# A change to a kernel

A Trainium2 kernel in raw Bass. Each change is traced through the code before it is run; then its result is given, and at the end why.

## The inputs

From the reference program:

~~~python
kernel_name = 'mk_vit_tower_d1_tok_img256_r4_b56edf'
~~~

The reference program's inputs, by name, type and shape:

~~~text
x: float32 [8, 64, 128, 64]
L0_tok_W: float32 [64, 1152]
L0_attn_w_qkv: float32 [64, 1536]
L0_attn_w_out: float32 [512, 64]
L0_attn_b_out: float32 [64]
L0_ffn_router_w1: float32 [64, 32]
L0_ffn_router_b1: float32 [32]
L0_ffn_router_w2: float32 [32, 6]
L0_ffn_router_b2: float32 [6]
L0_ffn_expert_w1: float32 [6, 64, 64]
L0_ffn_expert_b1: float32 [6, 64]
L0_ffn_expert_w2: float32 [6, 64, 64]
L0_ffn_expert_b2: float32 [6, 64]
L0_ffn_expert_w3: float32 [6, 64, 64]
L0_ffn_expert_b3: float32 [6, 64]
~~~

## The kernel

This version passes the check below. Parts that the changes do not touch are left out, as marked.

~~~python
from contextlib import ExitStack
import numpy as np
import concourse.bass as bass
from concourse import mybir
F32 = mybir.dt.float32
F32R = mybir.dt.float32r
ALU = mybir.AluOpType
ACT = mybir.ActivationFunctionType
AX = mybir.AxisListType
B, C, T, V = 8, 64, 128, 64
PATCH, STRIDE = 16, 8
NP = (T + STRIDE - PATCH) // STRIDE + 1
FREQ = PATCH // 2 + 1
D = 64
TOK = V * NP
P = 128
NT = TOK // P
CH = 512
NK = CH // P
H = 8
E = 6
PAIRS = E // 2
UNITS = PAIRS * 2
RH = 32
EPS = 1e-5
CG = 4
FOLD_K = CG * 2 * FREQ
WROWS = 32
FOLD_PARTS = (("fold", PATCH * CG), ("wfold", C // CG * D))
FIRST_PARTS = (("ident", P), ("wkv", 2 * H * D))
HEADS_PARTS = (("wqT", 4 * D), ("wo", 4 * D))
REST_PARTS = (("w1", E * D), ("w2", PAIRS * P), ("w3", PAIRS * D), ("rw1", P), ("b_out", D),
              ("b1", PAIRS), ("b2", PAIRS), ("rb1", 1), ("rw2", E), ("rb2", E),
              ("b3", D), ("sel", PAIRS * P), ("lower", E * E), ("halves", 2))
def width(parts):
    return sum(w for _, w in parts)
def columns(parts, name):
    start = 0
    for part, w in parts:
        if part == name:
            return slice(start, start + w)
        start += w
class Count:
    def __init__(self, register, scale, offset):
        self.register, self.scale, self.offset = register, scale, offset
    def __add__(self, n):
        return Count(self.register, self.scale, self.offset + n)
    def __sub__(self, n):
        return self + -n
    def __mul__(self, n):
        return Count(self.register, self.scale * n, self.offset * n)
    __rmul__ = __mul__
def value(n):
    return n.register * n.scale + n.offset if isinstance(n, Count) else n
def drain(i):
    return not isinstance(i, Count) and i >= B - 1
def last_step(i):
    return not isinstance(i, Count) and i == B
def constants():
    t, f = np.arange(PATCH), np.arange(FREQ)
    angle = 2 * np.pi * ((f[:, None] * t[None, :]) % PATCH) / PATCH
    dft = np.concatenate([np.cos(angle), -np.sin(angle)]) / np.sqrt(PATCH)
    dft[np.abs(dft) < 1e-12] = 0
    fold = np.zeros((CG, 2 * FREQ, PATCH, CG))
    for g in range(CG):
        fold[g, :, :, g] = dft
    sel = np.zeros((2, WROWS, PAIRS, 2, 64))
# ... lines 68 to 71 left out
    halves = np.zeros((2, WROWS, 2))
# ... lines 73 to 82 left out
def build(nc, x, fold_in, first_in, heads_in, rest_in, out):
    with ExitStack() as ctx:
        def sb(name, shape, dt=F32):
            return ctx.enter_context(nc.sbuf_tensor(name, shape, dt))
        def sem(name):
            return ctx.enter_context(nc.semaphore(name))
        bank = [ctx.enter_context(nc.psum_tensor(f"bank{n}", [P, CH], F32)) for n in range(8)]
# ... lines 90 to 93 left out
        fturn_ps = rh_ps = [bank[4], bank[3]]
        f_ps = bank[5:8]
        z3_ps = bank[7]
        def z2_ps(u, i):
            return bank[0] if drain(i) and u % 2 else bank[5]
        def wb_ps(u, i):
            if last_step(i):
                return (bank[6], bank[1], bank[4], bank[2], bank[0], bank[5])[u]
            return bank[1] if drain(i) and u % 2 else bank[6]
        def outturn_ps(i):
            return bank[3] if last_step(i) else bank[2] if drain(i) else bank[6]
        fold_all = sb("fold_all", [FOLD_K, width(FOLD_PARTS)])
        first_all = sb("first_all", [P, width(FIRST_PARTS)])
        heads_all = sb("heads_all", [P, width(HEADS_PARTS)])
# ... lines 108 to 111 left out
        ident_sb = first_all[:, columns(FIRST_PARTS, "ident")]
        wkv = first_all[:, columns(FIRST_PARTS, "wkv")].rearrange("p (h d) -> p h d", d=D)
# ... lines 114 to 129 left out
        tap = sb("tap", [P, 2, 4, D])
# ... lines 131 to 133 left out
        wkvT = sb("wkvT", [P, 2, 4, D])
# ... lines 135 to 145 left out
        xt_first = sb("xt_first", [P, NP + 1, 4, V])
        xt = sb("xt", [P, NP + 1, 4, V])
# ... lines 148 to 175 left out
        before = sb("before", [P, NT, E, E])
# ... lines 177 to 179 left out
        hid1 = [sb(f"hid1_{u}", [P, CH]) for u in range(UNITS)]
# ... lines 181 to 189 left out
        taps_dram = nc.dram_tensor("taps_dram", [PATCH, C, D], F32, kind="Internal").ap()
        fold_loaded = sem("fold_loaded")
        first_loaded = sem("first_loaded")
# ... lines 193 to 197 left out
        taps_loaded = sem("taps_loaded")
        prep = sem("prep")
        prep_turned = sem("prep_turned")
        prep_act = sem("prep_act")
        prep_mul = sem("prep_mul")
        x_loaded = sem("x_loaded")
        tok_done = sem("tok_done")
        hT_ready = sem("hT_ready")
        h_turned = sem("h_turned")
# ... lines 207 to 233 left out
        rh_ready = sem("rh_ready")
# ... lines 235 to 243 left out
        hid2_ready = sem("hid2_ready")
        hidw_ready = sem("hidw_ready")
# ... lines 246 to 250 left out
        LN_VAR = NT + 5
        LN_NORMED = NT + 9
        LN_STEPS = LN_NORMED + 2
        ROUTE_STEPS = 20
        def wait(eng, s, count):
            if isinstance(count, Count) or count > 0:
                eng.wait_ge(s, value(count))
        def steps(eng, step):
            step(-2, True, False, False, False)
            step(-1, True, True, False, False)
            step(0, True, True, True, False)
            step(1, True, True, True, True)
            with eng.Fori(0, B - 4) as n:
                step(Count(n, 1, 2), True, True, True, True)
            step(B - 2, False, True, True, True)
            step(B - 1, False, False, True, True)
            step(B, False, False, False, True)
        def patches_of(b):
            return xt_first if not isinstance(b, Count) and b == 0 else xt
        def group(tile):
            return (tile % NK) * 2 + tile // NK
        block = ctx.enter_context(nc.Block())
        @block.sync
        def _(sp):
            def load_x(b):
                xt = patches_of(b)
                b = value(b)
                for j in range(2):
                    src = x[b, :, :, :].rearrange("c (m q) v -> c m (q v)", q=STRIDE)
                    sp.dma_start(xt[64 * j:64 * j + 64, 0:NP].rearrange("c m s v -> c m (s v)"),
                                 src[:, :, 4 * j * V:(4 * j + 4) * V]).then_inc(x_loaded, 16)
                    sp.dma_start(xt[64 * j:64 * j + 64, NP],
                                 x[b, :, T - 1, :].unsqueeze(1).broadcast_to([C, 4, V])
                                 ).then_inc(x_loaded, 16)
            sp.dma_start(fold_all[:, :], fold_in).then_inc(fold_loaded, 16)
            load_x(0)
            sp.wait_ge(taps_copied, 1)
            rows = PATCH * CG
            for n in range(2):
                sp.dma_start(taps_dram.rearrange("t (g n c) o -> n (t g) (c o)", g=CG, n=2)[n],
                             taps_sb[n * rows:(n + 1) * rows, :]).then_inc(taps_stored, 16)
            sp.wait_ge(taps_stored, 32)
            for j in range(2):
                for half in range(2):
                    first = half * STRIDE + 4 * j
                    sp.dma_start(tap[64 * j:64 * j + 64, half],
                                 taps_dram[first:first + 4].rearrange("s c o -> c s o")
                                 ).then_inc(taps_loaded, 16)
            sp.dma_start(heads_all[:, :], heads_in).then_inc(heads_loaded, 16)
            sp.dma_start(rest_all[:, :], rest_in).then_inc(rest_loaded, 16)
            load_x(1)
            def step(i, do_t, do_a, do_b, do_c, more=True):
                if do_t and do_a and more:
                    sp.wait_ge(tok_done, value(i + 3))
                    load_x(i + 3)
                if do_c:
                    sp.wait_ge(out_ready, value(i))
                    for a in range(2):
                        dst = out[value(i - 1)].rearrange("(v c a k) o -> a v c (k o)", c=2, a=2, k=NK)
                        sp.dma_start(dst[a], out_sb[64 * a:64 * a + 64].rearrange(
                            "v c k o -> v c (k o)")).then_inc(out_stored, 16)
            step(-2, True, False, False, False)
            step(-1, True, True, False, False)
            step(0, True, True, True, False)
            step(1, True, True, True, True)
            with sp.Fori(0, B - 5) as n:
                step(Count(n, 1, 2), True, True, True, True)
            step(B - 3, True, True, True, True, more=False)
            step(B - 2, False, True, True, True)
            step(B - 1, False, False, True, True)
            step(B, False, False, False, True)
            sp.wait_ge(out_stored, 2 * 16 * B)
        @block.tensor
        def _(pe):
# ... lines 325 to 327 left out
                last = pe.matmul(f_ps[0][n * rows:(n + 1) * rows, :], fold_sb[:, :],
                                 wfold_sb[:, n * CH:(n + 1) * CH], start=True, stop=True)
            last.then_inc(taps_mul, 1)
            pe.wait_ge(prep, 3)
            for kv in range(2):
                for q in range(4):
                    last = pe.transpose(f_ps[2][:, (kv * 4 + q) * D:(kv * 4 + q + 1) * D],
                                        wkv[0:D, kv * H + 2 * q:kv * H + 2 * q + 2, :],
                                        ident_sb[0:D, 0:D])
            last.then_inc(prep_turned, 1)
            pe.wait_ge(taps_loaded, 64)
            def head_products():
                pe.wait_ge(heads_loaded, 16)
                pe.wait_ge(prep_act, 1)
                for h in range(H):
                    r = slice(64 * (h % 2), 64 * (h % 2) + 64)
                    last = pe.matmul(bank[4][r, (h // 2) * D:(h // 2 + 1) * D], wkvT[r, 0, h // 2, :],
                                     wqT_sb[r, h // 2, :], start=True, stop=True)
                last.then_inc(prep_mul, 1)
                for h in range(H):
                    r = slice(64 * (h % 2), 64 * (h % 2) + 64)
                    for copy in range(2):
                        col = (h // 2) * D
                        last = pe.matmul(bank[5 + h % 2][64 * copy:64 * copy + 64, col:col + D],
                                         wkvT[r, 1, h // 2, :], wo_sb[r, h // 2, :],
                                         start=True, stop=True)
                last.then_inc(prep_mul, 1)
            def tokens(b, part):
                if part == 0:
                    pe.wait_ge(x_loaded, value(64 * b + 64))
                for n in (2 * part, 2 * part + 1):
                    half, s = n // 4, n % 4
                    for c in range(2):
                        last = pe.matmul(tok_ps[64 * c:64 * c + 64, :], tap[:, half, s, :],
                                         patches_of(b)[:, 8 * c + half:8 * c + half + 8, s, :],
                                         start=(n == 0), stop=(n == 7))
                if part == 3:
                    last.then_inc(tok_done, 1)
            def scaled_products(b):
                pe.wait_ge(moment_copied, value(b + 1))
                pe.wait_ge(squared, value(2 * NT * b + 2 * NT))
                for h in range(H):
                    last = pe.matmul(u_ps[64 * (h % 2):64 * (h % 2) + 64, (h // 2) * D:(h // 2 + 1) * D],
                                     moment[:, h * D:(h + 1) * D], vo[:, h % 2, h // 2, :],
                                     start=True, stop=True)
                last.then_inc(u_done, 1)
            def gate_matrix(b):
                pe.wait_ge(u_copied, value(b + 1))
                for q in range(4):
                    last = pe.matmul(g_ps[:, 0:D], qkT[:, q].rearrange("p c i -> p (c i)"),
                                     u_sb[:, q, :], start=(q == 0), stop=(q == 3))
                last.then_inc(g_done, 1)
            def attention(b):
                pe.wait_ge(g_split, value(2 * b + 2))
                for n in range(NT):
                    for g in (g_h, g_l):
                        last = pe.matmul(y_ps[:, group(n) * D:(group(n) + 1) * D],
                                         xnT[:, n * P:(n + 1) * P], g[:, :],
                                         start=(g is g_h), stop=(g is g_l))
                last.then_inc(y_done, 1)
            def step(i, do_t, do_a, do_b, do_c):
                t, a, b, c = i + 2, i + 1, i, i - 1
                def turn_h():
                    pe.wait_ge(hT_ready, value(a + 1))
                    wait(pe, squared, 2 * NT * a)
                    for k in range(NK):
                        last = pe.transpose(hturn_ps[:, k * P:(k + 1) * P], hT[:, k * P:(k + 1) * P],
                                            ident_sb[:, :])
                    last.then_inc(h_turned, 1)
                def turn_weights():
                    if not isinstance(c, Count) and c in (0, B - 1):
                        pe.wait_ge(route, ROUTE_STEPS * (c + 1))
                    for k in range(NK):
                        last = pe.transpose(wturn_ps[0:2 * WROWS, k * P:(k + 1) * P],
                                            wsplit[:, 2 * k:2 * k + 2, :].bitcast(F32), ident_sb[:, :])
                    last.then_inc(w_turned, 1)
                def first(u, c=c):
                    pair, ch = u // 2, u % 2
                    if u == 0:
                        wait(pe, hid2_ready, UNITS * c)
                    elif u == 1 and drain(i) and c == b:
                        pe.wait_ge(hidw_ready, UNITS * c)
                    elif u == 1:
                        wait(pe, out_ready, c)
                    elif u == 2:
                        wait(pe, outT_ready, c)
                    else:
                        pe.wait_ge(hid1_ready, value(UNITS * c + u - 2))
                    for w in (w1_h, w1_l):
                        last = pe.matmul(f_ps[u % 3][:, :], w[:, pair * P:(pair + 1) * P],
                                         fT[:, ch * CH:(ch + 1) * CH],
                                         start=(w is w1_h), stop=(w is w1_l))
                    last.then_inc(z1_done, 1)
                def second(u, c=c):
                    if u < 2:
                        pe.wait_ge(hid1_ready, value(UNITS * c + 4))
                    if drain(i):
                        pe.wait_ge(hid2_ready, UNITS * c + max(u - 1, 0))
                    elif u > 0:
                        pe.wait_ge(hid2_ready, value(UNITS * c + u))
                    pe.matmul(z2_ps(u, i)[:, :], w2_sb[:, u // 2, :], hid1[u][:, :],
                              start=True, stop=True).then_inc(z2_done, 1)
                def spread(u):
                    pair, ch = u // 2, u % 2
                    if u == 0:
                        pe.wait_ge(hid1_ready, value(UNITS * c + 5))
                        pe.wait_ge(wT_ready, value(c + 1))
                    elif not last_step(i):
                        pe.wait_ge(hidw_ready, value(UNITS * c + (u - 1 if drain(i) else u)))
                    elif u == 3:
                        pe.wait_ge(out_ready, c)
                    elif u == 4:
                        pe.wait_ge(hid2_ready, UNITS * B)
                    r = slice(WROWS * ch, WROWS * ch + 2 * E)
                    pe.matmul(wb_ps(u, i)[:, :], sel_r[r, pair * P:(pair + 1) * P], wT[r, :],
                              start=True, stop=True).then_inc(wb_done, 1)
                def third(pair):
                    if pair == 0:
                        pe.matmul(z3_ps[:, :], b3_st[:, :], wT[:, :], start=True, stop=False)
                    pe.wait_ge(hidw_ready, value(UNITS * c + 2 * pair + 2))
                    for ch in range(2):
                        pe.matmul(z3_ps[64 * ch:64 * ch + 64, :], w3_sb[:, pair, :],
                                  hidw[(2 * pair + ch) % 4][:, :], start=False,
                                  stop=(pair == PAIRS - 1)).then_inc(z3_done, 1)
                def turn_out():
                    pe.wait_ge(outT_ready, value(c + 1))
                    if drain(i):
                        pe.wait_ge(h2_ready, B)
                    for k in range(NK):
                        last = pe.transpose(outturn_ps(i)[:, k * P:(k + 1) * P], outT[:, k * P:(k + 1) * P],
                                            ident_sb[:, :])
                    last.then_inc(out_turned, 1)
                def turn_f():
                    pe.wait_ge(lnb, value(LN_STEPS * b + LN_STEPS))
                    if do_c:
                        pe.wait_ge(wT_ready, value(c + 1))
                    else:
                        pe.wait_ge(hT_ready, b + 3)
                    for ch in range(2):
                        for k in range(NK):
                            last = pe.transpose(fturn_ps[ch][:, k * P:(k + 1) * P],
                                                f_split[:, group(ch * NK + k), :].bitcast(F32),
                                                ident_sb[:, :])
                        last.then_inc(f_turned, 1)
                def router_hidden():
                    pe.wait_ge(fT_ready, value(2 * b + 2))
                    for ch in range(2):
                        for w in (rw1_h, rw1_l):
                            last = pe.matmul(rh_ps[ch][:, :], w[:, :], fT[:, ch * CH:(ch + 1) * CH],
                                             start=(w is rw1_h), stop=(w is rw1_l))
                        last.then_inc(rh_done, 1)
                def logits():
                    pe.wait_ge(rh_ready, value(2 * b + 2))
                    for n in range(NT):
                        last = pe.matmul(logit_ps[:, group(n) * 8:group(n) * 8 + E],
                                         rhid[:, n * P:(n + 1) * P], rw2_sb[:, :], start=True, stop=True)
                    last.then_inc(logits_done, 1)
                def turn_xn():
                    pe.wait_ge(lna, value(LN_STEPS * a + LN_STEPS))
                    if do_b:
                        pe.wait_ge(u_copied, value(b + 1))
                    for ch in range(2):
                        for k in range(NK):
                            last = pe.transpose(xturn_ps[ch][:, k * P:(k + 1) * P],
                                                xn_split[:, group(ch * NK + k), :].bitcast(F32),
                                                ident_sb[:, :])
                        last.then_inc(xn_turned, 1)
# ... lines 495 to 509 left out
                def moments(n, a=a):
                    if n == 0:
                        if do_b:
                            pe.wait_ge(route, value(ROUTE_STEPS * b + 1))
                    pe.wait_ge(scaled_ready, value(NT * a + n + 2))
                    for tile in (n, n + 1):
                        r = 64 * (tile % 2)
                        pe.matmul(moment_ps[r:r + 64, :], xn[:, group(tile), :], scaled[tile % 4][:, :, :],
                                  start=(n == 0), stop=(n == NT - 2)).then_inc(moment_done, 1)
# ... lines 519 to 521 left out
                    return
                if not do_a and not do_b:
                    turn_weights()
                    second(4)
                    second(5)
                    for u in range(UNITS):
                        spread(u)
                    for pair in range(PAIRS):
                        third(pair)
                    turn_out()
                    return
                if do_a:
                    turn_h()
                if not do_b:
                    head_products()
                    for part in range(4):
                        tokens(t, part)
                    pe.wait_ge(prep, PREP_STEPS)
                if do_b and not do_c:
                    moments(NT - 2, b)
                    tokens(t, 0)
                    pe.wait_ge(prep_act, 4)
                    scaled_products(b)
                    tokens(t, 1)
# ... lines 546 to 576 left out
                if drain(i):
# ... lines 578 to 588 left out
                    second(5)
                    spread(5)
                    third(1)
                    third(2)
                    first(0, b)
                    first(1, b)
                    turn_out()
                    for u in range(2, UNITS):
                        first(u, b)
                    for u in range(4):
                        second(u, b)
                    return
                turn_xn()
                if do_c:
# ... lines 603 to 624 left out
                if do_b:
                    logits()
                    pe.wait_ge(rh_ready, value(2 * b + 2))
                if do_t and do_c:
                    tokens(t, 0)
# ... lines 630 to 653 left out
            steps(pe, step)
        @block.scalar
        def _(act):
            act.dma_start(first_all[:, :], first_in).then_inc(first_loaded, 16)
            act.wait_ge(taps_mul, 1)
            nc.scalar.activation(taps_sb[:, :], f_ps[0][:, :], ACT.Copy).then_inc(taps_copied, 1)
            act.wait_ge(prep_turned, 1)
            nc.scalar.activation(wkvT[:, :, :, :], f_ps[2][:, :].rearrange(
                "p (a q j) -> p a q j", a=2, q=4), ACT.Copy).then_inc(prep_act, 1)
            def copy_heads():
                act.wait_ge(prep_mul, 2)
                nc.scalar.activation(qkT[:, :, :, :], bank[4][:, 0:4 * D].rearrange(
                    "p (q i) -> p q i", q=4).unsqueeze(2).broadcast_to([P, 4, 2, D]), ACT.Copy,
                    scale=1.0 / TOK).then_inc(prep_act, 1)
                for n in range(2):
                    nc.scalar.activation(vo[:, n], bank[5 + n][:, 0:4 * D].rearrange(
                        "p (q o) -> p q o", q=4), ACT.Copy).then_inc(prep_act, 1)
            def step(i, do_t, do_a, do_b, do_c):
                t, a, b, c = i + 2, i + 1, i, i - 1
                def square(n):
                    for half in range(2):
                        m = 2 * n + half
                        act.wait_ge(kv_done, value(2 * NT * a + m + 1))
                        if half == 0:
                            wait(act, reduced, NT * a + n - 3)
                        nc.scalar.activation(squares[n % 4][:, half * H:(half + 1) * H, :],
                                             bank[m % 3][:, :].rearrange("p (h d) -> p h d", d=D),
                                             ACT.Square).then_inc(squared, 1)
                def std(n):
                    act.wait_ge(varred, value(NT * a + n + 2))
                    nc.scalar.activation(stdprod[:, n:n + 2, :], varprod[:, n:n + 2, :],
                                         ACT.Sqrt).then_inc(std_ready, 1)
                def relu1(u, c=c):
                    act.wait_ge(z1_done, value(UNITS * c + u + 1))
                    wait(act, z2_done, UNITS * (c - 1) + u + 1)
                    nc.scalar.activation(hid1[u][:, :], f_ps[u % 3][:, :], ACT.Relu,
                                         bias=b1_sb[:, u // 2:u // 2 + 1]).then_inc(hid1_ready, 1)
                def relu2(u, c=c):
                    act.wait_ge(z2_done, value(UNITS * c + u + 1))
                    wait(act, hidw_ready, UNITS * (c - 1) + u + 1)
                    nc.scalar.activation(hid2[u][:, :], z2_ps(u, i)[:, :], ACT.Relu,
                                         bias=b2_sb[:, u // 2:u // 2 + 1]).then_inc(hid2_ready, 1)
                def keep_h2():
                    wait(act, out_ready, c)
                    nc.scalar.activation(h2_keep[:, :, :], h2[:, :, :], ACT.Copy).then_inc(h2_kept, 1)
                def router_exp(count, dst, src):
                    act.wait_ge(route, value(ROUTE_STEPS * b + count))
                    nc.scalar.activation(rt[dst][:, :, :], rt[src][:, :, :], ACT.Exp).then_inc(route_exp, 1)
                def copy_f():
                    for ch in range(2):
                        act.wait_ge(f_turned, value(2 * b + ch + 1))
                        nc.scalar.activation(fT[:, ch * CH:(ch + 1) * CH], fturn_ps[ch][:, :],
                                             ACT.Copy).then_inc(fT_ready, 1)
                def router_relu():
                    for ch in range(2):
                        act.wait_ge(rh_done, value(2 * b + ch + 1))
                        wait(act, logits_done, b)
                        nc.scalar.activation(rhid[:, ch * CH:(ch + 1) * CH], rh_ps[ch][0:RH, :], ACT.Relu,
                                             bias=rb1_sb[:, 0:1]).then_inc(rh_ready, 1)
                def copy_out():
                    act.wait_ge(z3_done, value(UNITS * c + UNITS))
                    wait(act, out_turned, c)
                    nc.scalar.activation(outT[:, :], z3_ps[:, :], ACT.Copy).then_inc(outT_ready, 1)
                def copy_tokens():
                    act.wait_ge(tok_done, value(t + 1))
                    wait(act, h_turned, t)
                    nc.scalar.activation(hT[:, :].rearrange("p (k a v) -> p a k v", k=NK, a=2),
                                         tok_ps[:, :].rearrange("p (a k v) -> p a k v", k=NK, a=2),
                                         ACT.Copy).then_inc(hT_ready, 1)
                def norm_std(chain, count, st, ready):
                    act.wait_ge(chain, value(count + LN_VAR))
                    nc.scalar.activation(st["std"][:, :], st["var"][:, :], ACT.Sqrt).then_inc(ready, 1)
                if do_a:
                    act.wait_ge(h_turned, value(a + 1))
                    wait(act, bias_added, a)
                    wait(act, lna, LN_STEPS * a)
                    nc.scalar.activation(h_tok[:, :, :], hturn_ps[:, :].rearrange("p (g o) -> p g o", o=D),
                                         ACT.Copy).then_inc(h_ready, 1)
                if do_b and not do_c:
                    norm_std(lna, LN_STEPS * a, lnst["a"], lna_std)
                if do_c:
                    act.wait_ge(w_turned, value(c + 1))
                    wait(act, z3_done, UNITS * c)
                    nc.scalar.activation(wT[:, :], wturn_ps[0:2 * WROWS, :], ACT.Copy).then_inc(wT_ready, 1)
                if do_c and do_b:
                    relu1(0)
                    relu1(1)
                if do_b:
                    act.wait_ge(moment_done, value(NT * b + NT))
                    wait(act, u_done, b)
                    nc.scalar.activation(moment[:, :], moment_ps[:, :], ACT.Copy).then_inc(moment_copied, 1)
                if do_b:
                    act.wait_ge(u_done, value(b + 1))
                    wait(act, g_done, b)
                    nc.scalar.activation(u_sb[:, :, :], u_ps[:, 0:4 * D].rearrange(
                        "p (q o) -> p q o", q=4), ACT.Copy).then_inc(u_copied, 1)
                if do_a and (do_c or not do_b):
                    norm_std(lna, LN_STEPS * a, lnst["a"], lna_std)
                if do_a and not do_b:
                    copy_heads()
                if do_c and not do_b:
                    relu2(4)
                    relu2(5)
                if do_c:
                    keep_h2()
                if do_c and not do_b:
# ... lines 760 to 767 left out
                if drain(i):
# ... lines 769 to 773 left out
                    relu2(3)
                    router_relu()
                    relu2(4)
                    relu2(5)
                    router_exp(3, "exp", "shifted")
                    copy_out()
                    for u in range(3):
                        relu1(u, b)
                    router_exp(14, "exp2", "shifted2")
                    for u in range(3, UNITS):
                        relu1(u, b)
                    for u in range(4):
                        relu2(u, b)
                    return
                for ch in range(2):
                    act.wait_ge(xn_turned, value(2 * a + ch + 1))
                    nc.scalar.activation(xnT[:, ch * CH:(ch + 1) * CH], xturn_ps[ch][:, :],
                                         ACT.Copy).then_inc(xnT_ready, 1)
                if do_b and not do_c:
                    square(0)
# ... lines 794 to 807 left out
                    square(7)
                    router_exp(14, "exp2", "shifted2")
                    std(6)
                    return
                if do_c:
                    relu2(0)
                if do_b:
# ... lines 815 to 851 left out
        def _(pool):
            pool.wait_ge(rest_loaded, 16)
            def step(i, do_t, do_a, do_b, do_c):
                a = i + 1
                if do_a:
                    pool.wait_ge(h_ready, value(a + 1))
                    wait(pool, h2_ready, a)
                    nc.gpsimd.tensor_tensor(h_bias[:, :, :], h_tok[:, :, :],
                                            bout_bc[:, :].unsqueeze(1).broadcast_to([P, NT, D]),
                                            ALU.add).then_inc(bias_added, 1)
                    for n in range(NT):
                        pool.wait_ge(rstd_ready, value((NT * a + 2 * (n // 2) + 2)))
                        wait(pool, moment_done, NT * a + n - 3)
                        nc.gpsimd.tensor_tensor(
                            scaled[n % 4][:, :, :],
                            xn[:, group(n), :].unsqueeze(1).broadcast_to([P, H, D]),
                            rstd_kv[:, n, :].unsqueeze(2).broadcast_to([P, H, D]),
                            ALU.mult).then_inc(scaled_ready, 1)
            steps(pool, step)
        @block.vector
        def _(dve):
            vec = nc.vector
            bcast_d = lambda t: t.unsqueeze(2).broadcast_to([P, NT, D])
            bcast_e = lambda t: t.unsqueeze(2).broadcast_to([P, NT, E])
            vec.memset(zeros[:, :], 0.0).then_inc(prep, 1)
            dve.wait_ge(first_loaded, 16)
            vec.tensor_reduce(wmean[:, :], wkv[:, :, :], AX.X, ALU.add, negate=True).then_inc(prep, 1)
            dve.wait_ge(prep, 2)
            vec.scalar_tensor_tensor(wkv[:, :, :], wmean[:, :].unsqueeze(2).broadcast_to([P, 2 * H, D]),
# ... lines 881 to 927 left out
            def norm(dst, split, st, chain, base, std_sem, std_count):
                dve.wait_ge(std_sem, value(std_count))
                vec.reciprocal(st["rstd"][:, :], st["std"][:, :]).then_inc(chain, 1)
                dve.wait_ge(chain, value(base + NT + 8))
                vec.tensor_tensor(dst[:, :, :], centred[:, :, :], bcast_d(st["rstd"][:, :]),
                                  ALU.mult).then_inc(chain, 1)
                dve.wait_ge(chain, value(base + LN_NORMED))
                vec.tensor_copy(split[:, :, 0:D], dst[:, :, :]).then_inc(chain, 1)
                dve.wait_ge(chain, value(base + LN_NORMED + 1))
                vec.tensor_tensor(split[:, :, D:2 * D], dst[:, :, :], split[:, :, 0:D].bitcast(F32),
                                  ALU.subtract).then_inc(chain, 1)
# ... lines 939 to 941 left out
                def then(ins):
                    ins.then_inc(route, 1)
                    done[0] += 1
                def settle():
                    dve.wait_ge(route, value(base + done[0]))
# ... lines 947 to 954 left out
                    then(vec.tensor_tensor(rt["shifted"][:, :, :], rt["logit"][:, :, :], bcast_e(rs["max"][:, :]),
                                           ALU.subtract))
# ... lines 957 to 1001 left out
            def step(i, do_t, do_a, do_b, do_c):
                a, b, c = i + 1, i, i - 1
                def reduce(n):
                    dve.wait_ge(squared, value(2 * NT * a + 2 * n + 2))
                    vec.tensor_reduce(sumsq[:, n, :], squares[n % 4][:, :, :], AX.X,
                                      ALU.add).then_inc(reduced, 1)
                def vars_of(n):
                    dve.wait_ge(reduced, value(NT * a + n + 2))
                    vec.tensor_scalar(variance[:, n:n + 2, :], sumsq[:, n:n + 2, :], 1.0 / D, EPS,
                                      ALU.mult, ALU.add).then_inc(varred, 1)
                    dve.wait_ge(varred, value(NT * a + n + 1))
                    vec.tensor_tensor(varprod[:, n:n + 2, :], variance[:, n:n + 2, 0:H],
                                      variance[:, n:n + 2, H:2 * H], ALU.mult).then_inc(varred, 1)
                def rstd(n):
                    dve.wait_ge(std_ready, value((NT // 2) * a + n // 2 + 1))
                    vec.reciprocal(rstd_kv[:, n:n + 2, :], stdprod[:, n:n + 2, :]).then_inc(rstd_ready, 2)
                def weigh(u):
                    dve.wait_ge(hid2_ready, value(UNITS * c + u + 1))
                    dve.wait_ge(wb_done, value(UNITS * c + u + 1))
                    wait(dve, z3_done, UNITS * c + u - 3)
                    vec.tensor_tensor(hidw[u % 4][:, :], hid2[u][:, :], wb_ps(u, i)[:, :],
                                      ALU.mult).then_inc(hidw_ready, 1)
                def output():
                    dve.wait_ge(out_turned, value(c + 1))
                    dve.wait_ge(h2_kept, value(c + 1))
                    wait(dve, out_stored, 32 * c)
                    vec.tensor_tensor(out_sb[:, :, :, :].rearrange("p c k o -> p k c o"),
                                      outturn_ps(i)[:, :].rearrange("p (k c o) -> p k c o", k=NK, c=2),
                                      h2_keep[:, :, :].rearrange("p (k c) o -> p k c o", c=2),
                                      ALU.add).then_inc(out_ready, 1)
# ... lines 1032 to 1034 left out
                def split_g():
                    dve.wait_ge(g_done, value(b + 1))
                    wait(dve, y_done, b)
                    vec.tensor_copy(g_h[:, :], g_ps[:, 0:D]).then_inc(g_split, 1)
                    dve.wait_ge(g_split, value(2 * b + 1))
                    vec.tensor_tensor(g_l[:, :], g_ps[:, 0:D], g_h[:, :].bitcast(F32),
                                      ALU.subtract).then_inc(g_split, 1)
                def norm_a():
                    wait(dve, moment_done, NT * a)
                    wait(dve, scaled_ready, NT * a)
                    norm(xn, xn_split, lnst["a"], lna, LN_STEPS * a, lna_std, a + 1)
                def add_attention():
                    dve.wait_ge(y_done, value(b + 1))
                    dve.wait_ge(bias_added, value(b + 1))
                    wait(dve, h2_kept, b)
                    vec.tensor_tensor(h2[:, :, :], y_ps[:, :].rearrange("p (g o) -> p g o", o=D),
                                      h_bias[:, :, :], ALU.add).then_inc(h2_ready, 1)
                    dve.wait_ge(h2_ready, value(b + 1))
                    norm_stats(h2, lnst["b"], lnb, LN_STEPS * b)
                def norm_b():
                    wait(dve, f_turned, 2 * b)
                    norm(f_tok, f_split, lnst["b"], lnb, LN_STEPS * b, lnb_std, b + 1)
                if do_b and not do_c:
# ... lines 1058 to 1071 left out
                    vars_of(4)
                    routing(b, 0)
                    rstd(4)
                    reduce(6)
                    routing(b, 1)
                    reduce(7)
                    vars_of(6)
                    routing(b, 2)
# ... lines 1080 to 1093 left out
                if not do_a:
# ... lines 1095 to 1098 left out
                        routing(b, 0)
                    if do_c:
                        weigh(4)
                        weigh(5)
                    if do_b:
                        routing(b, 1)
                    if do_c:
                        output()
                    if do_b:
                        routing(b, 2)
                    return
                reduce(0)
                if do_c:
                    weigh(2)
# ... lines 1113 to 1142 left out
PREP_STEPS = 17
def kernel(**inputs):
# ... lines 1145 to 1158 left out
    wkv = w_qkv[:, H * D:]
# ... lines 1160 to 1178 left out
    def packed(names, height):
        array = np.zeros((height, width(names)), np.float32)
        for name, _ in names:
            array[:len(parts[name]), columns(names, name)] = parts[name]
        return array
# ... lines 1184 to 1187 left out
    for name, array in laid.items():
        array = np.ascontiguousarray(array)
        arrays[f"in_{name}"] = array
        args.append(nc.dram_tensor(f"in_{name}", array.shape, F32, kind="ExternalInput").ap())
    out = nc.dram_tensor("out", (B, TOK, D), F32, kind="ExternalOutput").ap()
# ... lines 1193 to 1196 left out
~~~

## The check

Each version is built for the chip and then run in the instruction-level simulator with its race detector on. The run must end, and the outputs must be finite and agree with the reference within bounds. A version can fail by a data race, a semaphore race, a deadlock, NaN or inf, wrong values, a read of memory that it has not written, or a refusal by the build. The simulator fills memory that was never written with NaN and refuses most reads of bytes that still belong to an earlier tile.

## Change 1, to the kernel above

~~~diff
--- before.py
+++ after.py
@@ -61,6 +61,7 @@
     angle = 2 * np.pi * ((f[:, None] * t[None, :]) % PATCH) / PATCH
     dft = np.concatenate([np.cos(angle), -np.sin(angle)]) / np.sqrt(PATCH)
     dft[np.abs(dft) < 1e-12] = 0
+    dft = dft.reshape(-1, 2, 2, 4).transpose(0, 2, 1, 3).reshape(-1, PATCH)
     fold = np.zeros((CG, 2 * FREQ, PATCH, CG))
     for g in range(CG):
         fold[g, :, :, g] = dft
@@ -94,14 +95,16 @@
         fturn_ps = rh_ps = [bank[4], bank[3]]
         f_ps = bank[5:8]
         z3_ps = bank[7]
+        def z1_ps(u, last_batch):
+            return bank[3] if last_batch and u % 3 == 2 else f_ps[u % 3]
         def z2_ps(u, i):
             return bank[0] if drain(i) and u % 2 else bank[5]
         def wb_ps(u, i):
             if last_step(i):
-                return (bank[6], bank[1], bank[4], bank[2], bank[0], bank[5])[u]
+                return (bank[6], bank[1], bank[4], bank[2], bank[3], bank[6])[u]
             return bank[1] if drain(i) and u % 2 else bank[6]
         def outturn_ps(i):
-            return bank[3] if last_step(i) else bank[2] if drain(i) else bank[6]
+            return bank[2] if drain(i) else bank[6]
         fold_all = sb("fold_all", [FOLD_K, width(FOLD_PARTS)])
         first_all = sb("first_all", [P, width(FIRST_PARTS)])
         heads_all = sb("heads_all", [P, width(HEADS_PARTS)])
@@ -200,6 +203,7 @@
         prep_turned = sem("prep_turned")
         prep_act = sem("prep_act")
         prep_mul = sem("prep_mul")
+        first_x_loaded = sem("first_x_loaded")
         x_loaded = sem("x_loaded")
         tok_done = sem("tok_done")
         hT_ready = sem("hT_ready")
@@ -272,30 +276,31 @@
         block = ctx.enter_context(nc.Block())
         @block.sync
         def _(sp):
-            def load_x(b):
+            def load_x(b, halves=(0, 1)):
                 xt = patches_of(b)
+                loaded = first_x_loaded if xt is xt_first else x_loaded
                 b = value(b)
-                for j in range(2):
+                for j in halves:
                     src = x[b, :, :, :].rearrange("c (m q) v -> c m (q v)", q=STRIDE)
                     sp.dma_start(xt[64 * j:64 * j + 64, 0:NP].rearrange("c m s v -> c m (s v)"),
-                                 src[:, :, 4 * j * V:(4 * j + 4) * V]).then_inc(x_loaded, 16)
+                                 src[:, :, 4 * j * V:(4 * j + 4) * V]).then_inc(loaded, 16)
                     sp.dma_start(xt[64 * j:64 * j + 64, NP],
                                  x[b, :, T - 1, :].unsqueeze(1).broadcast_to([C, 4, V])
-                                 ).then_inc(x_loaded, 16)
+                                 ).then_inc(loaded, 16)
             sp.dma_start(fold_all[:, :], fold_in).then_inc(fold_loaded, 16)
-            load_x(0)
+            load_x(0, (0,))
             sp.wait_ge(taps_copied, 1)
             rows = PATCH * CG
             for n in range(2):
                 sp.dma_start(taps_dram.rearrange("t (g n c) o -> n (t g) (c o)", g=CG, n=2)[n],
                              taps_sb[n * rows:(n + 1) * rows, :]).then_inc(taps_stored, 16)
+            load_x(0, (1,))
             sp.wait_ge(taps_stored, 32)
             for j in range(2):
-                for half in range(2):
-                    first = half * STRIDE + 4 * j
-                    sp.dma_start(tap[64 * j:64 * j + 64, half],
-                                 taps_dram[first:first + 4].rearrange("s c o -> c s o")
-                                 ).then_inc(taps_loaded, 16)
+                sp.dma_start(tap[64 * j:64 * j + 64].rearrange("c h s o -> c (h s) o"),
+                             taps_dram[8 * j:8 * j + 8].rearrange("t c o -> c t o")
+                             ).then_inc(taps_loaded, 16)
+            sp.dma_start(first_all[:, :], first_in).then_inc(first_loaded, 16)
             sp.dma_start(heads_all[:, :], heads_in).then_inc(heads_loaded, 16)
             sp.dma_start(rest_all[:, :], rest_in).then_inc(rest_loaded, 16)
             load_x(1)
@@ -328,14 +333,15 @@
                 last = pe.matmul(f_ps[0][n * rows:(n + 1) * rows, :], fold_sb[:, :],
                                  wfold_sb[:, n * CH:(n + 1) * CH], start=True, stop=True)
             last.then_inc(taps_mul, 1)
-            pe.wait_ge(prep, 3)
-            for kv in range(2):
-                for q in range(4):
-                    last = pe.transpose(f_ps[2][:, (kv * 4 + q) * D:(kv * 4 + q + 1) * D],
-                                        wkv[0:D, kv * H + 2 * q:kv * H + 2 * q + 2, :],
-                                        ident_sb[0:D, 0:D])
-            last.then_inc(prep_turned, 1)
-            pe.wait_ge(taps_loaded, 64)
+            pe.wait_ge(taps_loaded, 32)
+            def turn_heads():
+                pe.wait_ge(prep, 3)
+                for kv in range(2):
+                    for q in range(4):
+                        last = pe.transpose(f_ps[2][:, (kv * 4 + q) * D:(kv * 4 + q + 1) * D],
+                                            wkv[0:D, kv * H + 2 * q:kv * H + 2 * q + 2, :],
+                                            ident_sb[0:D, 0:D])
+                last.then_inc(prep_turned, 1)
             def head_products():
                 pe.wait_ge(heads_loaded, 16)
                 pe.wait_ge(prep_act, 1)
@@ -353,8 +359,10 @@
                                          start=True, stop=True)
                 last.then_inc(prep_mul, 1)
             def tokens(b, part):
-                if part == 0:
-                    pe.wait_ge(x_loaded, value(64 * b + 64))
+                if part == 0 and patches_of(b) is xt_first:
+                    pe.wait_ge(first_x_loaded, 64)
+                elif part == 0:
+                    pe.wait_ge(x_loaded, value(64 * b))
                 for n in (2 * part, 2 * part + 1):
                     half, s = n // 4, n % 4
                     for c in range(2):
@@ -403,10 +411,15 @@
                     last.then_inc(w_turned, 1)
                 def first(u, c=c):
                     pair, ch = u // 2, u % 2
-                    if u == 0:
+                    last_batch = drain(i) and c == b
+                    if last_batch and u == 0:
+                        pe.wait_ge(hid2_ready, UNITS * c - 1)
+                    elif last_batch and u == 1:
+                        pe.wait_ge(hidw_ready, UNITS * c - 1)
+                    elif last_batch and u == 2:
+                        pe.wait_ge(rh_ready, 2 * B)
+                    elif u == 0:
                         wait(pe, hid2_ready, UNITS * c)
-                    elif u == 1 and drain(i) and c == b:
-                        pe.wait_ge(hidw_ready, UNITS * c)
                     elif u == 1:
                         wait(pe, out_ready, c)
                     elif u == 2:
@@ -414,7 +427,7 @@
                     else:
                         pe.wait_ge(hid1_ready, value(UNITS * c + u - 2))
                     for w in (w1_h, w1_l):
-                        last = pe.matmul(f_ps[u % 3][:, :], w[:, pair * P:(pair + 1) * P],
+                        last = pe.matmul(z1_ps(u, last_batch)[:, :], w[:, pair * P:(pair + 1) * P],
                                          fT[:, ch * CH:(ch + 1) * CH],
                                          start=(w is w1_h), stop=(w is w1_l))
                     last.then_inc(z1_done, 1)
@@ -436,8 +449,8 @@
                         pe.wait_ge(hidw_ready, value(UNITS * c + (u - 1 if drain(i) else u)))
                     elif u == 3:
                         pe.wait_ge(out_ready, c)
-                    elif u == 4:
-                        pe.wait_ge(hid2_ready, UNITS * B)
+                    elif u == 5:
+                        pe.wait_ge(hidw_ready, UNITS * c + 1)
                     r = slice(WROWS * ch, WROWS * ch + 2 * E)
                     pe.matmul(wb_ps(u, i)[:, :], sel_r[r, pair * P:(pair + 1) * P], wT[r, :],
                               start=True, stop=True).then_inc(wb_done, 1)
@@ -522,19 +535,27 @@
                     return
                 if not do_a and not do_b:
                     turn_weights()
-                    second(4)
-                    second(5)
+                    second(2)
+                    second(3)
                     for u in range(UNITS):
                         spread(u)
+                        if u == 1:
+                            second(4)
+                        elif u == 4:
+                            second(5)
                     for pair in range(PAIRS):
                         third(pair)
                     turn_out()
                     return
+                if not do_b:
+                    pe.wait_ge(first_loaded, 16)
                 if do_a:
                     turn_h()
                 if not do_b:
+                    turn_heads()
+                    tokens(t, 0)
                     head_products()
-                    for part in range(4):
+                    for part in range(1, 4):
                         tokens(t, part)
                     pe.wait_ge(prep, PREP_STEPS)
                 if do_b and not do_c:
@@ -589,14 +610,12 @@
                     second(5)
                     spread(5)
                     third(1)
+                    for u in range(UNITS):
+                        first(u, b)
                     third(2)
-                    first(0, b)
-                    first(1, b)
+                    second(0, b)
                     turn_out()
-                    for u in range(2, UNITS):
-                        first(u, b)
-                    for u in range(4):
-                        second(u, b)
+                    second(1, b)
                     return
                 turn_xn()
                 if do_c:
@@ -654,12 +673,12 @@
             steps(pe, step)
         @block.scalar
         def _(act):
-            act.dma_start(first_all[:, :], first_in).then_inc(first_loaded, 16)
             act.wait_ge(taps_mul, 1)
             nc.scalar.activation(taps_sb[:, :], f_ps[0][:, :], ACT.Copy).then_inc(taps_copied, 1)
-            act.wait_ge(prep_turned, 1)
-            nc.scalar.activation(wkvT[:, :, :, :], f_ps[2][:, :].rearrange(
-                "p (a q j) -> p a q j", a=2, q=4), ACT.Copy).then_inc(prep_act, 1)
+            def copy_turned_heads():
+                act.wait_ge(prep_turned, 1)
+                nc.scalar.activation(wkvT[:, :, :, :], f_ps[2][:, :].rearrange(
+                    "p (a q j) -> p a q j", a=2, q=4), ACT.Copy).then_inc(prep_act, 1)
             def copy_heads():
                 act.wait_ge(prep_mul, 2)
                 nc.scalar.activation(qkT[:, :, :, :], bank[4][:, 0:4 * D].rearrange(
@@ -686,7 +705,7 @@
                 def relu1(u, c=c):
                     act.wait_ge(z1_done, value(UNITS * c + u + 1))
                     wait(act, z2_done, UNITS * (c - 1) + u + 1)
-                    nc.scalar.activation(hid1[u][:, :], f_ps[u % 3][:, :], ACT.Relu,
+                    nc.scalar.activation(hid1[u][:, :], z1_ps(u, drain(i) and c == b)[:, :], ACT.Relu,
                                          bias=b1_sb[:, u // 2:u // 2 + 1]).then_inc(hid1_ready, 1)
                 def relu2(u, c=c):
                     act.wait_ge(z2_done, value(UNITS * c + u + 1))
@@ -729,6 +748,8 @@
                     wait(act, lna, LN_STEPS * a)
                     nc.scalar.activation(h_tok[:, :, :], hturn_ps[:, :].rearrange("p (g o) -> p g o", o=D),
                                          ACT.Copy).then_inc(h_ready, 1)
+                if do_a and not do_b:
+                    copy_turned_heads()
                 if do_b and not do_c:
                     norm_std(lna, LN_STEPS * a, lnst["a"], lna_std)
                 if do_c:
@@ -752,8 +773,8 @@
                 if do_a and not do_b:
                     copy_heads()
                 if do_c and not do_b:
-                    relu2(4)
-                    relu2(5)
+                    for u in range(2, UNITS):
+                        relu2(u)
                 if do_c:
                     keep_h2()
                 if do_c and not do_b:
@@ -774,16 +795,16 @@
                     relu2(3)
                     router_relu()
                     relu2(4)
+                    router_exp(3, "exp", "shifted")
                     relu2(5)
-                    router_exp(3, "exp", "shifted")
-                    copy_out()
-                    for u in range(3):
+                    for u in range(4):
                         relu1(u, b)
                     router_exp(14, "exp2", "shifted2")
-                    for u in range(3, UNITS):
-                        relu1(u, b)
-                    for u in range(4):
-                        relu2(u, b)
+                    relu1(4, b)
+                    relu1(5, b)
+                    copy_out()
+                    relu2(0, b)
+                    relu2(1, b)
                     return
                 for ch in range(2):
                     act.wait_ge(xn_turned, value(2 * a + ch + 1))
@@ -808,6 +829,15 @@
                     square(7)
                     router_exp(14, "exp2", "shifted2")
                     std(6)
+                    return
+                if not do_b:
+                    for n in range(NT):
+                        square(n)
+                        if n in (2, 4, 6):
+                            std(n - 2)
+                        if n == 4:
+                            copy_tokens()
+                    std(NT - 2)
                     return
                 if do_c:
                     relu2(0)
@@ -1072,8 +1102,8 @@
                     vars_of(4)
                     routing(b, 0)
                     rstd(4)
+                    routing(b, 1)
                     reduce(6)
-                    routing(b, 1)
                     reduce(7)
                     vars_of(6)
                     routing(b, 2)
@@ -1099,13 +1129,23 @@
                         routing(b, 0)
                     if do_c:
                         weigh(4)
-                        weigh(5)
                     if do_b:
                         routing(b, 1)
                     if do_c:
-                        output()
+                        weigh(5)
                     if do_b:
                         routing(b, 2)
+                    if do_c:
+                        output()
+                    return
+                if not do_b:
+                    for n in range(NT):
+                        reduce(n)
+                        if n % 2:
+                            vars_of(n - 1)
+                        elif n:
+                            rstd(n - 2)
+                    rstd(NT - 2)
                     return
                 reduce(0)
                 if do_c:
~~~

### Trace

1. Hunks in order.
- `constants`: `dft` columns permuted.
- Banks: `z1_ps` added (bank 3 for u%3==2 of the last batch); last-step `wb_ps` becomes 6,1,4,2,3,6; last-step `outturn_ps` becomes bank 2.
- `first_x_loaded` added; `load_x` takes halves; the tap load becomes two DMAs; `first_all` moves to the sp queue.
- PE preamble: `taps_loaded` 32, `turn_heads` deferred, new waits in `tokens`.
- `first`, `spread`: new waits. PE last step, step -1 and drain step reordered.
- ACT: `copy_turned_heads` deferred, `relu1` bank, drain and last-step order, new step -1 branch.
- DVE: `reduce(6)` after `routing(b, 1)` at step 0; drain order; new step -1 branch.

2. Does the permutation match the tap load? `dft` is [18,16]. `reshape(-1, 2, 2, 4)` gives (f, half, j, s), and the transpose gives (f, j, half, s), so stored tap t' = 8j+4·half+s. The old load took `half * STRIDE + 4 * j + s` into `tap[64j.., half, s]`. The new one takes `taps_dram[8 * j:8 * j + 8]` into `(h s)`, which is t' = 8j+4h+s. Both sides are [64,8,64], dim 0 is the partition, and (h s) merges contiguously. The permutation is undone exactly. The remaining lines of `constants` are left out; no printed line gives `dft` another consumer.

3. Load counts. Tap DMAs: 2×16 = 32, and PE waits 32, the full total. `first_x_loaded`: two halves × two DMAs × 16 = 64, and the wait is 64. `x_loaded`: batch 1 gives 64 against `64 * b` = 64, and batch 2 gives 128. `load_x(2)` is issued only after `tok_done` ≥ 2, and that follows the wait for 64, so increments of two batches never mix under one wait. The Trainium skill's DMA page says only the full count means that all data landed; every wait here is at a full count. For a Count, `patches_of` returns `xt`, so the right semaphore is chosen.

4. Who orders `first_all` for PE now that `prep` 3 left the preamble? Step -2 only runs tokens (its lines are partly left out), which need `tap` and `xt_first`. Step -1 begins with `pe.wait_ge(first_loaded, 16)` before `turn_h` reads `ident_sb`. `turn_heads` keeps `pe.wait_ge(prep, 3)` for the changed `wkv`. DVE already waits `first_loaded`. Covered.

5. Step -1 banks. The alias lines of `tok_ps` and `hturn_ps` are left out. `turn_h` waits on `squared`, which points to banks 0 to 2. `turn_heads` writes bank 7. `tokens(t, 0)` now runs before `wkvT` is copied: could `tok_ps` be bank 7? In steady steps `tokens(t, 0)` follows `pe.wait_ge(rh_ready, 2b+2)`, the release of banks 4 and 3. The old code ran tokens straight after `head_products` filled bank 4 with no wait on its copy, so bank 4 is out and bank 3 fits. Tokens left open across `head_products` then share no bank with 4, 5 or 6.

6. Startup cycle? ACT step -1: h_tok copy (`h_turned` 1), then `copy_turned_heads` (`prep_turned` 1), then norm, then `copy_heads`. PE: `turn_h`, `turn_heads`, `tokens(1,0)`, then `prep_act` 1. Tokens need `load_x(1)`, issued with no semaphore wait after the tap loads. Each wait points backwards.

7. New square/reduce branches, a=0.
- ACT: sq0, 1, 2, std0, sq3, 4, std2, tokens copy, sq5, 6, std4, sq7, std6.
- DVE: red0, red1, vars0, red2, rstd0, red3, vars2, red4, rstd2, red5, vars4, red6, rstd4, red7, vars6, rstd6.
- sq4 needs reduced 1 and sq7 needs 4, both met. std0 needs vars0, which needs sq1. rstd0 needs std0 after sq2. std6 needs vars6, which needs sq7.
- rstd(n) sits after reduce(n+2), so a PE that ran `moments(n)` before the kv product of tile n+2 would stick; that PE order is left out and cannot be judged. The printed `moments(NT - 2, b)` in the next step shows moments lagging.
- `copy_tokens` (t=1) waits `tok_done` 2 and `h_turned` 1, both earlier.

8. Step 0: `routing(b, 1)` before `reduce(6)`. Would ACT stall on reduced? sq7 needs reduced NT·a+4, reached before `vars_of(4)`. The first router exp is among left-out lines ahead of `square(7)`. Nothing printed needs `reduce(6)` before it.

9. Drain step, B=8, i=7, c=6, b=7. Last-batch z1 uses banks 5,6,3,5,6,3.
- first(0), bank 5: waits hid2_ready 41, so relu2(4) of batch 6 is done. z2 of u=5 is in bank 0, so 41 suffices.
- first(1), bank 6: hidw_ready 41, so weigh(4) is done; weigh(5) reads bank 1.
- first(2), bank 3: rh_ready 16, so `rh_ps[1]` has been read. Could logits share bank 3? The steady path writes tokens after that same wait with DVE still reading logits, so no.
- first(3..5): hid1_ready 43, 44, 45, so relu1(0..2) have read their banks.
- third(2), bank 7: z1 no longer touches it.
- second(0), bank 5: hid1_ready 46 covers relu1(3). second(1), bank 0: hid2_ready 42 covers relu2(5).

10. Does the drain order close a cycle? DVE: routing0, weigh4, routing1, weigh5, routing2, output. ACT: relu2(4), exp 3, relu2(5), relu1(0..3), exp 14, relu1(4,5), copy_out, relu2(0,1). weigh4 comes before routing1, so first(1) proceeds and first(3) needs only relu1(0). routing1 needs at most the first exp. weigh5 releases third(2), then copy_out, then turn_out. exp 14 needs relu1(3) issued, which needs first(3), independent of weigh5. relu2(0) follows copy_out and matches second(0), before `turn_out`. No cycle, as far as routing's split is visible.

11. Last step, i=8, c=7.
- second(2): hid2 43, bank 5. second(3): hid2 44, bank 0. hid1[2,3] are covered by 46.
- second(4): spread(0) waited hid1 47, and hid2 45 frees bank 5. second(5): hid2 46; relu2(3) sits behind relu1(5) in ACT's strict FIFO, so hid1[5] exists.
- spread(0), bank 6: hid1 47 covers relu1(4). spread(1), bank 1: third(2) waited hidw 42. spread(3), bank 2: out_ready 7.
- spread(4), bank 3: relu1(5) is the last reader of z1 there. PE already waited hid2 43 and more, and relu2(0) follows relu1(5) in ACT order.
- spread(5), bank 6: hidw 43, so weigh(0) has read it.
- turn_out, bank 2: third(2) waited hidw 48, past weigh(3).
- third(0), bank 7: outT_ready 7 was waited by the previous turn_out.

12. Progress in the last step: weigh(4) needs z3_done 43 from third(0), after spread(5), which needs only weigh(0). ACT's relu2(2..5) match second(2..5), and second(5) needs only relu2(3). hidw slots and hid2 reuse keep their waits. No stall.

13. Weighing: no printed line shows a fault. The riskiest new access is z1 in bank 3, then spread(4) over it; `pe.wait_ge(rh_ready, 2 * B)` and the hid2 waits close it. The residue is the unseen PE moment order against the new DVE order, and the bank aliases. A pass is expected.

Verdict before the run: it passes the check (chance of passing: 82 in 100).

### Result

The version passed the check.

## Why change 1 passed

A near version failed with a data race:

~~~text
RaceCondition: Single-core race (core 0)
READ(first_all) without proper synchronization with prior op WRITE(first_all) that updates first_loaded to 16, but this READ only waited on first_loaded >= 0. The prior op is SDMA packets on HWDGE queue of SP (qSPDynamicHW) engines 0,1,2,3,4,5,6,7,8,9,10,11,12,13,14,15 (#9 on engine 0).
Prior Instruction I-63 :  SP DMACopy out=[dt.float32@first_all_set:[[1152, 128], [1, 1152]]] in=[dt.float32@in_first_set:[[1152, 128], [1, 1152]]] queue=qSPDynamicHW mode=Copy oob_is_err=True cce_op=AluOpType.bypass single_packet=False ant_dge_precooked=True  update:S[first_loaded]+=16
[cut]
~~~

From that version to this one:

~~~diff
--- before.py
+++ after.py
@@ -548,4 +548,6 @@
                     turn_out()
                     return
+                if not do_b:
+                    pe.wait_ge(first_loaded, 16)
                 if do_a:
                     turn_h()
~~~

The change removes `pe.wait_ge(prep, 3)` from the tensor preamble and puts it inside `turn_heads()`, which runs after `turn_h()`. That wait had also covered `ident_sb`, a slice of `first_all`: the vector engine passes `dve.wait_ge(first_loaded, 16)` before its `prep` increments 2 and 3. At step -1 `turn_h()` waits only for `hT_ready` 1, since `wait(pe, squared, 2 * NT * a)` with a = 0 emits nothing. The scalar copy behind `hT_ready` follows token products that need only taps and patches. The load now also starts later, on the sync queue behind the tap loads.

The added `pe.wait_ge(first_loaded, 16)`, under `if not do_b:`, gives the order before the first transpose. Without it the near version raced: WRITE(first_all) by I-63 on the SP queue, against a READ that "only waited on first_loaded >= 0". The printed part cuts off the reader; likely it is the `turn_h()` transpose on `ident_sb`, the only place that the added line newly guards.

The rule is that a read of DMA-written bytes must be ordered after that DMA's completion, here by a wait, direct or through another engine, for the full increment of 16. The message applies it, and the Trainium skill's DMA page states that only the full count means the data landed.

The trace in hindsight. The forecast was right. Step 4 decided it: it asks who orders `first_all` once `prep` 3 has left the preamble, and closes on the very line that the near version lacks.

Step 5 rests on a guess that `tok_ps` is bank 3, and step 9 on an inference that logits do not use it; step 7 leaves the tensor order of `moments` open, and steps 8 and 10 depend on unprinted routing. Step 11 passes over spread(2) in bank 4, whose place is unchanged; `pe.wait_ge(route, ROUTE_STEPS * (c + 1))` in `turn_weights` covers the router read there.

The pass settles these doubts for the simulator's check: no cycle at start-up and no bank conflict seen. A run on a chip: not run.

To carry over. When a wait on a derived semaphore is moved behind other work, or a load moves to a later place or another queue, list every buffer that the wait covered indirectly and find the new wait before the first read of each.
